# A change to a kernel

A Trainium2 kernel in raw Bass. Each change is traced through the code before it is run; then its result is given, and at the end why.

## The inputs

From the reference program:

~~~python
kernel_name = 'mk_hybrid_d1_jaxref_r4_1fb269'
~~~

The reference program's inputs, by name, type and shape:

~~~text
L0_attn_a_x: float32 [2, 2048, 256]
L0_attn_a_WQ: float32 [256, 256]
L0_attn_a_bQ: float32 [256]
L0_attn_a_WK: float32 [256, 256]
L0_attn_a_bK: float32 [256]
L0_attn_a_WV: float32 [256, 256]
L0_attn_a_bV: float32 [256]
L0_attn_a_WO: float32 [256, 256]
L0_attn_a_bO: float32 [256]
L0_attn_a_WQr: float32 [16, 16]
L0_attn_a_WKr: float32 [16, 16]
L0_attn_b_A_log: float32 [256, 16]
L0_attn_b_D_param: float32 [256]
L0_attn_b_W_bc: float32 [256, 32]
L0_attn_b_W_dt: float32 [256, 64]
L0_attn_b_W_dtproj: float32 [64, 256]
L0_attn_b_b_dtproj: float32 [256]
L0_ffn_router_w: float32 [64, 256]
L0_ffn_w_gate: float32 [64, 256, 192]
L0_ffn_w_up: float32 [64, 256, 192]
L0_ffn_w_down: float32 [64, 192, 256]
L0_ffn_ws_gate_up: float32 [256, 384]
L0_ffn_ws_down: float32 [192, 256]
~~~

## The kernel

This version passes the check below. Parts that the changes do not touch are left out, as marked.

~~~python
from contextlib import ExitStack
import numpy as np
import concourse.bass as bass
from concourse import mybir
F32 = mybir.dt.float32
BF16 = mybir.dt.bfloat16
I32 = mybir.dt.int32
U32 = mybir.dt.uint32
ALU = mybir.AluOpType
ACT = mybir.ActivationFunctionType
AX = mybir.AxisListType
P = 128
BATCH, SEQ, D = 2, 2048, 256
TOK = BATCH * SEQ
TILES = TOK // P
DC = D // P
HEADS, DK = 16, 16
GT = 4
GROUP = GT * P
GROUPS = TOK // GROUP
KT = SEQ // P
QC = SEQ // GROUP
LN_EPS = 1e-5
BANK = 512
EXPERTS, TOP, CAP, FF = 64, 8, 128, 192
FC, FP = 2, 96
# ... lines 27 to 34 stand in the diff
class Mem:
    def __init__(self, nc, ctx, tag):
        self.nc, self.ctx, self.tag = nc, ctx, tag
        self.sems = []
        ctx.callback(self.clear)
    def sb(self, name, shape, dt=F32):
        return self.ctx.enter_context(self.nc.sbuf_tensor(f"{self.tag}_{name}", shape, dt))
    def ps(self, name, shape, dt=F32):
        return self.ctx.enter_context(self.nc.psum_tensor(f"{self.tag}_{name}", shape, dt))
    def sem(self, name):
        self.sems.append(self.nc.alloc_semaphore(f"{self.tag}_{name}"))
# ... lines 46 to 59 left out
    def __init__(self, eng, turn, a=1, b=0, held=None):
        self.eng, self.turn, self.a, self.b = eng, turn, a, b
# ... lines 62 to 73 left out
def v(x):
    return x.value() if isinstance(x, Step) else x
def early(n, k):
    return isinstance(n, int) and n < k
def turns(eng, body, count, ring, first, last):
    assert (last - first) % ring == 0 and first >= 1
    for n in range(first):
        body(n, n % ring, n // ring, count - 1 - n)
    with eng.Fori(0, (last - first) // ring) as i:
        at = Step(eng, i)
        for n in range(first, first + ring):
            body(at * ring + n, n % ring, at + n // ring, count - last)
    for n in range(last, count):
        body(n, n % ring, n // ring, count - 1 - n)
def tile_of(x_sb, t):
    return x_sb[:, bass.ds(t, 1), :].rearrange("p a d -> p (a d)")
# ... lines 90 to 95 left out
def layer_norm_stats(dve, own, rows, stats, mom, var_ready):
    for j, x in enumerate(rows):
# ... lines 98 to 111 left out
def phase_qkv(nc, io, x_sb, v_sb, ident, q_dram, k_dram, sums, table):
    with ExitStack() as ctx:
# ... lines 114 to 126 left out
        xnT = m.sb("xnT", [P, 2, DC, GROUP])
        full = m.sb("full", [P, 2, GROUP])
        rest = m.sb("rest", [P, 2, GROUP])
        parts = m.sb("parts", [P, 2, 4, 3, GROUP], BF16)
        zeros = m.sb("zeros", [P, ROW])
        pT = m.ps("pT", [P, DC, BANK])
        pQK = m.ps("pQK", [P, 4, BANK])
        pV = m.ps("pV", [P, 2, BANK])
        w_in = m.sem("w_in")
        x_in = m.sem("x_in")
        consts = m.sem("consts")
# ... lines 138 to 162 left out
        FIRST, LAST = 2, GROUPS - 2
        @block.sync
        def _(sp):
# ... lines 166 to 168 left out
            def group(n, s, turn, ahead):
                b, col = v(n) // QC, (v(n) % QC) * GROUP
                for j in range(4):
                    sp.wait_ge(parts_ready, v(n * 4 + (j + 1)))
                    side, c2 = (q_dram, k_dram)[j // 2], j % 2
                    dst = side.rearrange("a (b r) n -> r a b n", b=BATCH)
                    sp.dma_start(dst[c2 * P:(c2 + 1) * P, :, bass.ds(b, 1), bass.ds(col, GROUP)]
                                 .rearrange("r a b n -> r a (b n)"), parts[:, s, j, :, :]).then_inc(stored[s], 16)
            turns(sp, group, GROUPS, 2, FIRST, LAST)
# ... lines 178 to 180 left out
        def _(pool):
# ... lines 182 to 197 left out
            turns(pool, group, GROUPS, 2, FIRST, LAST)
        @block.scalar
        def _(act):
# ... lines 201 to 207 left out
            for s in "qk":
                for h in range(P // DK):
                    act.dma_start(wr[s][DK * h:DK * h + DK, DK * h:DK * h + DK], ranks[s]).then_inc(blocks, 16)
# ... lines 211 to 235 left out
            turns(act, group, GROUPS, 2, FIRST, LAST)
            act.wait_ge(cleared, 16 * (len(sums) + 1))
        @block.vector
        def _(dve):
            for n, s in enumerate("qk"):
# ... lines 241 to 252 left out
            def norm(n):
                own = Chain(dve, dve_own, n * OWN_LN)
                rows = [tile_of(x_sb, v(n * GT) + j) for j in range(GT)]
                layer_norm_stats(dve, own, rows, stats, mom, var_ready)
                assert own.n == OWN_LN
# ... lines 258 to 260 left out
                for j in range(GT):
                    dve.tensor_scalar(xn[:, j, :], rows[j], mom[:, 4, j:j + 1], rstd[:, j:j + 1],
                                      ALU.subtract, ALU.mult).then_inc(xn_ready, 1)
            def group(n, s, turn, ahead):
# ... lines 265 to 275 left out
                b = v(n) // QC
                for j in range(2):
                    dve.wait_ge(v_done, v(n * 2 + (j + 1)))
                    kt = (v(n) % QC) * GT + 2 * j
                    dst = v_sb[:, bass.ds(b, 1), :, bass.ds(kt, 2), :]
                    dve.tensor_tensor(dst.rearrange("p b h t d -> p (b h) t d"),
                                      pV[:, j, :].rearrange("p (t h d) -> p h t d", t=2, h=HEADS),
                                      bv[:, :].rearrange("p (h a d) -> p h a d", h=HEADS, a=1)
                                      .to_broadcast([P, HEADS, 2, DK]), ALU.add).then_inc(v_out, 1)
            OWN_LN = 10
            norm(0)
            turns(dve, group, GROUPS, 2, FIRST, LAST)
            dve.wait_ge(v_out, 2 * GROUPS)
        @block.tensor
        def _(pe):
            pe.wait_ge(consts, 5)
            pe.wait_ge(w_in, 96)
            pe.wait_ge(blocks, 16 * 2 * (P // DK))
            for n, s in enumerate("qk"):
# ... lines 295 to 319 left out
            def group(n, s, turn, ahead):
                pe.wait_ge(xnT_ready, v(n + 1))
                for j in range(4):
                    side, c2 = "qk"[j // 2], j % 2
                    if not early(n, 1):
                        pe.wait_ge(part0_ready, v(n * 4 + (j - 3)))
                    for c in range(DC):
                        t = pe.matmul(pQK[:, j, :], wf[side][:, c, c2 * P:(c2 + 1) * P], xnT[:, s, c, :],
# ... lines 328 to 337 left out
                                          w_sb["v"][:, c, :], start=(c == 0), stop=(c == DC - 1))
                    t.then_inc(v_done, 1)
            turn_group(0)
            turns(pe, group, GROUPS, 2, FIRST, LAST)
def phase_attention(nc, v_sb, a_sb, q_dram, k_dram):
    SLOTS = 3
    NH = BATCH * HEADS
    STEPS = QC * KT
# ... lines 346 to 358 stand in the diff
        mx = m.sb("mx", [P, KT])
        nm = m.sb("nm", [P, SHIFT_ROWS, KT], BF16)
        nmT = m.sb("nmT", [SHIFT_ROWS * KT, P], BF16)
        identb = m.sb("identb", [P, P], BF16)
        comb = m.sb("comb", [P, QC, DK + 1])
# ... lines 364 to 374 stand in the diff
        acc_clear = m.sem("acc_clear")
        v_in = m.sem("v_in")
        row_scored = m.sem("row_scored")
        maxed = m.sem("maxed")
        col_scored = m.sem("col_scored")
        expd = m.sem("expd")
        summed = m.sem("summed")
# ... lines 382 to 387 left out
        nmT_ready = m.sem("nmT_ready")
        inverted = m.sem("inverted")
        normed = m.sem("normed")
        block = ctx.enter_context(nc.Block())
        def heads(eng, head, first=FIRST, last=LAST):
            for n in range(first):
                head(n, n % SLOTS, n // SLOTS, NH - 1 - n)
            with eng.Fori(0, (last - first) // SLOTS) as i:
                at = Step(eng, i)
                for n in range(first, first + SLOTS):
                    head(SLOTS * at + n, n % SLOTS, at + n // SLOTS, SLOTS)
            for n in range(last, NH):
# ... lines 400 to 411 stand in the diff
                for r in range(SHIFT_ROWS):
                    sp.dma_start(qs[s][PAIR_ROWS + r:PAIR_ROWS + r + 1, :].rearrange("a (t n) -> a t n", t=KT),
                                 nmT[KT * r:KT * r + KT, :]).then_inc(shift_in[s], 16)
            def head(n, s, turn, ahead):
                if ahead >= 2:
                    if not start(n):
                        sp.wait_ge(summed, v(GR * n - 1))
                    load(n + 2, (s + 2) % SLOTS)
                if ahead >= 1:
                    shift(n + 1, (s + 1) % SLOTS)
            load(0, 0)
            load(1, 1)
            shift(0, 0)
            heads(sp, head)
        @block.gpsimd
        def _(pool):
            make_identity(pool, identb[:, :], consts, 0)
            pool.memset(comb[:, :, :], 0.0).then_inc(consts, 1)
            for c in range(QC):
                pool.wait_ge(consts, 3 + c)
                pool.affine_select(out=comb[:, c, :], in_=comb[:, c, :], compare_op=ALU.not_equal, fill=1.0,
                                   base=-32 * c, pattern=[[-1, DK + 1]], channel_multiplier=1).then_inc(consts, 1)
            for s in range(SLOTS):
                pool.wait_ge(consts, 7 + 2 * s)
                pool.memset(ks[s][PAIR_ROWS:ROWS, :], 1.0).then_inc(consts, 1)
                pool.wait_ge(consts, 8 + 2 * s)
                pool.memset(vh[s][:, :, DK:DK + 1], 1.0).then_inc(consts, 1)
            pool.wait_ge(consts, 7 + 2 * SLOTS)
            def fetch(n, s):
                src = v_sb[:, :, :, :, :].rearrange("p b h t d -> p (b h) t d")[:, bass.ds(v(n), 1), :, :]
                pool.tensor_copy(vh[s][:, :, 0:DK], src.rearrange("p n t d -> p (n t) d")).then_inc(v_in, 1)
            def head(n, s, turn, ahead):
                if ahead >= 2:
                    if not start(n):
                        pool.wait_ge(summed, v(GR * n))
                    fetch(n + 2, (s + 2) % SLOTS)
            fetch(0, 0)
            fetch(1, 1)
            heads(pool, head)
        @block.scalar
        def _(act):
# ... lines 453 to 456 left out
                act.activation(acc_sb[:, :], pA[:, :], ACT.Copy).then_inc(acc_out, 1)
            def head(n, s, turn, ahead):
                for g in range(GR):
                    if not (start(n) and g < 2):
                        act.wait_ge(summed, v(GR * n + g - 1))
                    for j in range(HALF):
                        k = HALF * g + j
# ... lines 464 to 470 stand in the diff
        @block.vector
        def _(dve):
            dve.memset(pA[:, :], 0.0).then_inc(acc_clear, 1)
            def maxima(n, s, steps):
                for k in steps:
                    dve.wait_ge(row_scored, v(STEPS * n + k + 1))
                    dve.tensor_reduce(mx4[s][:, k // QC, k % QC:k % QC + 1], pR[:, (s + k) % 3, :],
                                      AX.X, ALU.max).then_inc(maxed, 1)
            def negate(n, s):
                dve.wait_ge(maxed, v(STEPS * n + STEPS))
                dve.tensor_reduce(mx[:, :], mx4[s][:, :, :], AX.X, ALU.max).then_inc(mx_ready, 1)
                dve.wait_ge(mx_ready, v(n + 1))
                dve.wait_ge(nm_turned, v(n))
                dve.tensor_scalar(nm[:, 0, :], mx[:, :], -1.0, None, ALU.mult).then_inc(nm_hi, 1)
                dve.wait_ge(nm_hi, v(n + 1))
                dve.scalar_tensor_tensor(out=nm[:, 1, :], in0=mx[:, :], scalar=-1.0, in1=nm[:, 0, :],
                                         op0=ALU.mult, op1=ALU.subtract).then_inc(nm_ready, 1)
            def send(n, s, turn_before, first=False):
                dve.wait_ge(nm_turned, v(n + 1))
                if not first:
                    dve.wait_ge(shift_in[(s + 2) % SLOTS], v(16 * SHIFT_ROWS * (turn_before + 1)))
                dve.tensor_copy(nmT[:, :], NT).then_inc(nmT_ready, 1)
            def normalise(n):
                dve.wait_ge(combined, v(n + 1))
                dve.reciprocal(rden[:, :, :], O[:, :, :, DK:DK + 1].rearrange("p t c a -> p c (t a)"))\
                   .then_inc(inverted, 1)
                dve.wait_ge(inverted, v(n + 1))
                dst = a_sb[:, :, :, :, :].rearrange("p b h t d -> p (b h) t d")[:, bass.ds(v(n), 1), :, :]
                dve.tensor_tensor(dst.rearrange("p n (c t) d -> p (n c) t d", c=QC),
                                  O[:, :, :, 0:DK].rearrange("p t c d -> p c t d"),
                                  rden[:, :, :].rearrange("p c (t a) -> p c t a", a=1).to_broadcast([P, QC, GT, DK]),
                                  ALU.mult).then_inc(normed, 1)
# ... lines 503 to 518 stand in the diff
            negate(0, 0)
            send(0, 0, 0, first=True)
            maxima(1, 1, range(LEAD))
            heads(dve, head)
            normalise(NH - 1)
            dve.wait_ge(normed, NH)
        @block.tensor
# ... lines 526 to 547 stand in the diff
                    if g == 0:
                        pe.wait_ge(v_in, v(n + 1))
                        if not start(n):
                            pe.wait_ge(acc_out, v(n))
                for j in range(QC * half, QC * half + QC):
                    t, c = (HALF * g + j) // QC, j % QC
                    mm = pe.matmul(pA[32 * c:32 * c + DK + 1, :], vh[s][:, t, :],
                                   probs[:, (HALF * g + j) % (2 * HALF), :],
# ... lines 556 to 574 stand in the diff
                if g > 0:
                    values(n, s, g - 1, half)
                elif not start(n):
# ... lines 578 to 606 stand in the diff
        wo = m.sb("wo", [P, DC, D])
        bo = m.sb("bo", [P, D])
        rows = m.sb("rows", [P, 2, GT, D])
        aT = m.sb("aT", [P, 2, DC, GROUP])
        pT = m.ps("pT", [P, DC, BANK])
        pO = m.ps("pO", [P, 2, BANK])
        w_in = m.sem("w_in")
        staged = m.sem("staged")
# ... lines 615 to 625 left out
        def _(pool):
            pool.wait_ge(w_in, 32)
            with pool.Fori(0, GROUPS) as g:
                rows_g = x_sb[:, bass.ds(g * GT, GT), :]
# ... lines 630 to 633 left out
        def _(act):
            def stage(n, s):
                if not early(n, 2):
                    act.wait_ge(turned, v(n - 1))
                src = a_sb[:, bass.ds(v(n) // QC, 1), :, bass.ds((v(n) % QC) * GT, GT), :]
                act.activation(rows[:, s, :, :].rearrange("p t (h d) -> p h t d", d=DK),
# ... lines 640 to 651 left out
        def _(dve):
            def group(n, s, turn, ahead):
                for j in range(2):
                    dve.wait_ge(made, v(n * 2 + (j + 1)))
                    dve.wait_ge(biased, v(n + 1))
                    pair = x_sb[:, bass.ds(v(n * GT) + 2 * j, 2), :]
                    dve.tensor_tensor(pair, pair, pO[:, j, :].rearrange("p (t d) -> p t d", t=2), ALU.add)\
# ... lines 659 to 662 left out
        def _(pe):
            pe.wait_ge(w_in, 32)
            def turn_group(n, s):
# ... lines 666 to 668 left out
                for c in range(DC):
                    for t in range(GT):
                        mm = pe.transpose(pT[:, c, t * P:(t + 1) * P], rows[:, s, t, c * P:(c + 1) * P], ident[:, :])
                mm.then_inc(turned, 1)
            def group(n, s, turn, ahead):
# ... lines 674 to 676 left out
                for j in range(2):
                    if not early(n, 1):
                        pe.wait_ge(added, v(n * 2 + (j - 1)))
                    for t in range(2):
                        for c in range(DC):
                            at = (2 * j + t) * P
                            mm = pe.matmul(pO[:, j, t * D:(t + 1) * D], aT[:, s, c, at:at + P], wo[:, c, :],
                                           start=(c == 0), stop=(c == DC - 1))
                    mm.then_inc(made, 1)
            turn_group(0, 0)
            turns(pe, group, GROUPS, 2, 2, GROUPS - 2)
def phase_route(nc, io, tag, x_sb, ident, table, order, xnT_all):
    G = 4
    N = TILES // G
    HT = TILES // 2
    with ExitStack() as ctx:
# ... lines 693 to 701 left out
        rows = m.sb("rows", [P, 2, G, ROW])
        xnT = m.sb("xnT", [P, DC, GROUP])
# ... lines 704 to 706 left out
        left = m.sb("left", [P, G, EXPERTS])
# ... lines 708 to 714 left out
        pT = m.ps("pT", [P, DC, BANK])
        pL = m.ps("pL", [P, 2, BANK])
        pV = m.ps("pV", [P, BANK])
        VT = pV[:, 0:2 * P]
        w_in = m.sem("w_in")
        consts = m.sem("consts")
# ... lines 721 to 740 left out
        FIRST, LAST = 2, N - 2
        @block.sync
        def _(sp):
            sp.dma_start(rw[:, :], io["router_w"]).then_inc(w_in, 16)
            dst = table[0:TOK, :].rearrange("(h t p) c -> p h t c", p=P, h=2)
            def group(n, s, turn, ahead):
                sp.wait_ge(weights, v(n + 1))
                for h in range(2):
                    sp.dma_start(dst[:, h, bass.ds(v(n * 2), 2), :], rows[:, s, 2 * h:2 * h + 2, :])\
                      .then_inc(stored[s], 16)
            turns(sp, group, N, 2, FIRST, LAST)
# ... lines 752 to 754 left out
        def _(pool):
# ... lines 756 to 760 left out
            turns(pool, group, N, 2, FIRST, LAST)
        @block.scalar
        def _(act):
            def copy_xnT(n):
# ... lines 765 to 768 left out
                act.activation(xnT_all[:, :, bass.ds(v(n * GROUP), GROUP)], pT[:, :, :], ACT.Copy).then_inc(kept, 1)
            def group(n, s, turn, ahead):
# ... lines 771 to 775 left out
                act.activation(ex[:, :, :], less[:, :, :], ACT.Exp).then_inc(exp_ready, 1)
            copy_xnT(0)
            turns(act, group, N, 2, FIRST, LAST)
            act.wait_ge(kept, N)
        @block.vector
        def _(dve):
# ... lines 782 to 790 left out
            def norm(n, s, turn):
# ... lines 792 to 794 left out
                for q in range(G):
                    dve.tensor_scalar(rows[:, s, q, 0:D], tile_of(x_sb, v(n * 2) + HT * (q // 2) + q % 2),
# ... lines 797 to 801 left out
            def group(n, s, turn, ahead):
# ... lines 803 to 821 left out
                for q in range(G):
                    own(dve.match_replace(left[:, q, :], top[:, q, :], lg[:, q, :], NEG))
                own.settle()
                own(dve.tensor_tensor(mask[:, :, :], left[:, :, :], lg[:, :, :], ALU.not_equal))
# ... lines 826 to 828 left out
                rk = rank[:, :].rearrange("p (h t) -> p h t", h=2)[:, :, bass.ds(v(n * 2), 2)]
# ... lines 830 to 841 left out
                assert own.n == OWN_ROUTE
                dve.tensor_tensor(rows[:, s, :, D:ROW], exm[:, :, :],
                                  rden[:, :].rearrange("p (g a) -> p g a", a=1).to_broadcast([P, G, EXPERTS]),
                                  ALU.mult).then_inc(weights, 1)
            def keep_order(n):
                dve.wait_ge(val_turned, v(n + 1))
                dve.tensor_copy(order[:, bass.ds(v(n * 256), 256)], VT).then_inc(val_out, 1)
            moments(0)
            norm(0, 0, 0)
            turns(dve, group, N, 2, FIRST, LAST)
# ... lines 852 to 855 left out
        def _(pe):
            pe.wait_ge(w_in, 16)
            for c in range(DC):
                mm = pe.transpose(pT[:, c, 0:EXPERTS], rw[:, c * P:(c + 1) * P], ident[0:EXPERTS, 0:EXPERTS])
            mm.then_inc(rw_turned, 1)
            pe.wait_ge(rwT_ready, 1)
            def turn_group(n, s):
# ... lines 863 to 865 left out
                for c in range(DC):
                    for q in range(G):
                        mm = pe.transpose(pT[:, c, q * P:(q + 1) * P], rows[:, s, q, c * P:(c + 1) * P], ident[:, :])
                mm.then_inc(turned, 1)
            def logits_of(n, s):
# ... lines 871 to 873 left out
                for q in range(G):
                    for c in range(DC):
                        mm = pe.matmul(pL[:, s, q * EXPERTS:(q + 1) * EXPERTS], xnT[:, c, q * P:(q + 1) * P],
                                       rwT[:, c, :], start=(c == 0), stop=(c == DC - 1))
                mm.then_inc(logits, 1)
            def group(n, s, turn, ahead):
# ... lines 880 to 885 left out
                for j in range(2):
                    mm = pe.transpose(VT[:, j * P:(j + 1) * P], val[:, j, :, :].rearrange("p h e -> p (h e)"),
                                      ident[:, :])
                mm.then_inc(val_turned, 1)
            turn_group(0, 0)
            logits_of(0, 0)
            turns(pe, group, N, 2, FIRST, LAST)
def phase_experts(nc, io, tag, x_sb, ident, order, xnT_all, table, sums):
    R = 6
    LEAD = 4
    HALF = 16 * R // 2
    G = 4
    N = TILES // G
    HT = TILES // 2
    with ExitStack() as ctx:
        m = Mem(nc, ctx, tag)
        firsts = m.sb("firsts", [P, CAP])
        both = m.sb("both", [EXPERTS, 2 * CAP])
# ... lines 904 to 911 left out
        s_gu = m.sb("s_gu", [FP, 2, 2 * FC, GROUP])
        s_hh = m.sb("s_hh", [FP, 2, FC, GROUP])
# ... lines 914 to 925 left out
        pX = m.ps("pX", [P, 2, BANK])
        pG = m.ps("pG", [P, 2, BANK])
        pY = m.ps("pY", [P, 2, BANK])
        pI = m.ps("pI", [P, BANK])
# ... lines 930 to 943 left out
        consts = m.sem("consts")
# ... lines 945 to 956 left out
        FIRST = R + 1
        LAST = FIRST + (EXPERTS - FIRST - LEAD) // R * R
        @block.sync
        def _(sp):
            sp.dma_start(s_wgu[:, :, :], io["ws_gate_up"].rearrange("(c p) n -> p c n", p=P)).then_inc(s_w_in, 16)
            sp.dma_start(s_wd[:, :, :], io["ws_down"].rearrange("(c p) n -> p c n", p=FP)).then_inc(s_w_in, 16)
            def expert(n, s, turn, ahead):
                if isinstance(n, int) and n == R:
# ... lines 965 to 968 left out
                for name, tile in (("w_gate", wg), ("w_up", wu)):
                    sp.dma_start(tile[:, s, :, :], io[name][bass.ds(v(n), 1), :, :]
                                 .rearrange("e (p c) f -> p (e c) f", c=DC)).then_inc(w_in[s], 16)
                sp.dma_start(wd[:, s, :, :], io["w_down"][bass.ds(v(n), 1), :, :]
                             .rearrange("e (p c) f -> p (e c) f", c=FC)).then_inc(w_in[s], 16)
            turns(sp, expert, EXPERTS, R, FIRST, LAST)
        @block.gpsimd
        def _(pool):
# ... lines 977 to 979 left out
            def shared_add(n):
                for h in range(2):
                    pool.wait_ge(s_y_ready, v(n * 2 + (h + 1)))
                    rows = x_sb[:, bass.ds(v(n * 2) + HT * h, 2), :]
                    pool.tensor_tensor(rows, rows, s_y[:, h, :].rearrange("p (t d) -> p t d", t=2), ALU.add)\
# ... lines 985 to 999 left out
            def gather(n, s, turn):
                pool.tensor_tensor(idx[s][:, :], ids[:, bass.ds(v(n), 1)], zero[:, :], ALU.add).then_inc(idx_ready, 1)
# ... lines 1002 to 1005 left out
                pool.indirect_dma_start(out=xg[s][:, :], out_offset=None, in_=table[:, :],
                                        in_offset=bass.IndirectOffsetOnAxis(ap=idx[s][:, 0:1], axis=0))\
                    .then_inc(x_in[s], 16)
            def expert(n, s, turn, ahead):
                if not early(n, 2):
                    pool.wait_ge(summed[s % 2], v(turn * HALF + 16 * (s // 2)))
                if ahead >= LEAD:
                    gather(n + LEAD, (s + LEAD) % R, turn + (s + LEAD) // R)
# ... lines 1014 to 1017 left out
                pool.indirect_dma_start(out=sums[s % 2][:, :],
                                        out_offset=bass.IndirectOffsetOnAxis(ap=idx[s][:, 0:1], axis=0),
# ... lines 1020 to 1060 left out
        def _(dve):
# ... lines 1062 to 1082 left out
            def weigh(n, s, turn):
                dve.wait_ge(down, v(n + 1))
                if not early(n, R):
                    dve.wait_ge(summed[s % 2], v(turn * HALF + (16 * (s // 2 + 1) - HALF)))
# ... lines 1087 to 1099 left out
        def _(pe):
            pe.wait_ge(s_w_in, 32)
            def shared_down(n, s, h):
# ... lines 1103 to 1105 left out
                for q in range(2):
                    for c in range(FC):
                        at = (2 * h + q) * P
                        mm = pe.matmul(pY[:, h, q * D:(q + 1) * D], s_hh[:, s, c, at:at + P], s_wd[:, c, :],
                                       start=(c == 0), stop=(c == FC - 1))
                mm.then_inc(s_down, 1)
            def shared(n, s, turn, ahead):
                for f in range(2 * FC):
                    if not early(n, 1):
                        pe.wait_ge(s_out, v(n * 4 + (f - 3)))
                    for c in range(DC):
                        mm = pe.matmul(s_bank[f], s_wgu[:, c, f * FP:(f + 1) * FP],
                                       xnT_all[:, c, bass.ds(v(n * GROUP), GROUP)],
                                       start=(c == 0), stop=(c == DC - 1))
                    mm.then_inc(s_gated, 1)
# ... lines 1121 to 1129 left out
            def turn_x(n, s, turn):
# ... lines 1131 to 1134 left out
                for c in range(DC):
                    mm = pe.transpose(pX[:, s % 2, c * P:(c + 1) * P], cols[:, c, :], ident[:, :])
                mm.then_inc(turned, 1)
            def down_product(n, s):
# ... lines 1139 to 1141 left out
                for c in range(FC):
                    mm = pe.matmul(pY[:, s % 2, 0:D], hh[:, s % 2, c * P:(c + 1) * P], wd[:, s, c, :],
                                   start=(c == 0), stop=(c == FC - 1))
                mm.then_inc(down, 1)
            def expert(n, s, turn, ahead):
# ... lines 1147 to 1152 left out
                for k, w in enumerate((wg, wu)):
                    cols = w[:, s, :, :].rearrange("p c (f k) -> p c k f", k=FC)
                    for f in range(FC):
                        for c in range(DC):
                            at = (FC * k + f) * P
                            mm = pe.matmul(pG[0:FP, s % 2, at:at + P], cols[:, c, f, :],
                                           xT[:, s % 2, c * P:(c + 1) * P], start=(c == 0), stop=(c == DC - 1))
                mm.then_inc(gated, 1)
# ... lines 1161 to 1165 left out
def phase_merge(nc, tag, x_sb, sums, out):
    with ExitStack() as ctx:
        m = Mem(nc, ctx, tag)
        part = m.sb("part", [P, 2, 2, GT, D])
# ... lines 1170 to 1173 left out
        FIRST, LAST = 2, GROUPS - 2
# ... lines 1175 to 1177 left out
        def _(sp):
            def load(n, s):
                if not early(n, 2):
                    sp.wait_ge(added, v((n - 1) * 2))
                for q in range(2):
                    src = sums[q][0:TOK, :].rearrange("(t p) d -> p t d", p=P)
                    sp.dma_start(part[:, s, q, :, :], group_of(src, n)).then_inc(s_in[s], 16)
# ... lines 1185 to 1194 left out
        def _(dve):
            def group(n, s, turn, ahead):
                dve.wait_ge(s_in[s], v(turn * 32 + 32))
                for q in range(2):
# ... lines 1199 to 1201 left out
                    dve.tensor_tensor(row, row, part[:, s, q, :, :], ALU.add).then_inc(added, 1)
# ... lines 1203 to 1213 left out
STATES, DT_RANK = 16, 64
BC = 2 * STATES
def phase_ssm_in(nc, io, tag, x_sb, sums, ident, xnT, delta, du, bc3, negA, dcol, sel, bc_dram):
    with ExitStack() as ctx:
# ... lines 1218 to 1223 left out
        part = m.sb("part", [P, 2, 2, GT, D])
# ... lines 1225 to 1249 left out
        consts = m.sem("consts")
# ... lines 1251 to 1273 left out
        FIRST, LAST = 2, GROUPS - 2
        def cols(a, n):
            at = bass.ds(v(n * GROUP), GROUP)
            return a[:, :, at] if len(a.shape) == 3 else a[:, at]
        @block.sync
        def _(sp):
            def load(n, s):
                if not early(n, 2):
                    sp.wait_ge(merged, v(n * 2 - 2))
                for q in range(2):
                    src = sums[q][0:TOK, :].rearrange("(t p) d -> p t d", p=P)
                    sp.dma_start(part[:, s, q, :, :], src[:, bass.ds(v(n * GT), GT), :]).then_inc(s_in[s], 16)
# ... lines 1286 to 1295 left out
            def group(n, s, turn, ahead):
# ... lines 1297 to 1299 left out
                sp.dma_start(bc_dram[:, bass.ds(v(n * GROUP), GROUP)], bc_row[:, s, :]).then_inc(row_stored[s], 16)
# ... lines 1301 to 1304 left out
        def _(pool):
            pool.memset(mhalf[:, :], -0.5).then_inc(consts, 1)
            pool.memset(sel[:, :, :], 0.0).then_inc(consts, 1)
# ... lines 1308 to 1312 left out
            def merge(n, s, turn):
                pool.wait_ge(s_in[s], v(turn * 32 + 32))
                rows = x_sb[:, bass.ds(v(n * GT), GT), :]
                for q in range(2):
                    if q:
                        pool.wait_ge(merged, v(n * 2 + 1))
                    pool.tensor_tensor(rows, rows, part[:, s, q, :, :], ALU.add).then_inc(merged, 1)
# ... lines 1320 to 1337 left out
        def _(act):
            act.wait_ge(w_in, 16 * 8)
            act.activation(alog[:, :, :], alog[:, :, :], ACT.Exp).then_inc(a_ready, 1)
# ... lines 1341 to 1343 left out
            def group(n, s, turn, ahead):
# ... lines 1345 to 1366 left out
                act.activation(e[:, :, :], size[:, :, :], ACT.Exp, scale=-1.0).then_inc(e_ready, 1)
# ... lines 1368 to 1430 left out
        def _(pe):
            pe.wait_ge(w_in, 16 * 8)
            def turn_group(n):
# ... lines 1434 to 1436 left out
                for c in range(DC):
                    for q in range(GT):
                        mm = pe.transpose(pT[:, c, q * P:(q + 1) * P], xn[:, q, c * P:(c + 1) * P], ident[:, :])
                mm.then_inc(turned, 1)
            def group(n, s, turn, ahead):
# ... lines 1442 to 1444 left out
                for c in range(DC):
                    mm = pe.matmul(pL[0:DT_RANK, :], wdt[:, c, :], cols(xnT, n)[:, c, :],
                                   start=(c == 0), stop=(c == DC - 1))
                mm.then_inc(projected, 1)
                if not early(n, 1):
                    pe.wait_ge(bc_ready, v(n * 2))
                for c in range(DC):
                    mm = pe.matmul(pB[0:3 * BC, :], wbc[:, c, :], cols(xnT, n)[:, c, :],
                                   start=(c == 0), stop=(c == DC - 1))
                mm.then_inc(projected, 1)
# ... lines 1455 to 1457 left out
                for c in range(DC):
                    mm = pe.matmul(pD[:, c, :], wdp[:, c * P:(c + 1) * P], low[:, :], start=True, stop=True)
                mm.then_inc(dt_done, 1)
# ... lines 1461 to 1464 left out
def phase_scan(nc, tag, ident, xnT, delta, du, bc3, negA, dcol, sel, bc_dram):
    SPAN = GROUP
    SPANS = SEQ // SPAN
    STEPS = SPANS * STATES
# ... lines 1469 to 1472 left out
    with ExitStack() as ctx:
# ... lines 1474 to 1483 left out
        consts = m.sem("consts")
# ... lines 1485 to 1505 left out
        def at(b, k):
# ... lines 1507 to 1530 left out
        def _(pool):
            for i, sem in enumerate(from_one):
# ... lines 1533 to 1548 left out
            def outputs(b, k):
# ... lines 1550 to 1552 left out
                before = hc_before(k)
                pool.wait_ge(summed, b * STEPS + ((0 if before is None else before + 1) + 1))
# ... lines 1555 to 1587 left out
        def _(dve):
# ... lines 1589 to 1600 left out
            def outputs(b, k):
# ... lines 1602 to 1604 left out
                before = hc_before(k)
                dve.wait_ge(summed, b * STEPS + ((0 if before is None else before + 1) + 1))
# ... lines 1607 to 1624 left out
        def _(pe):
# ... lines 1626 to 1631 left out
            def total(b, k):
# ... lines 1633 to 1639 left out
                for c in range(DC):
                    mm = pe.matmul(pY[:, c, :], ident[:, :], hc[hc_slot(k)][:, c, :],
                                   start=(n == 0), stop=(n == STATES - 1))
                mm.then_inc(summed, 1)
# ... lines 1644 to 1651 left out
def phase_ssm_out(nc, tag, x_sb, yT, ident):
    with ExitStack() as ctx:
# ... lines 1654 to 1662 left out
        def _(act):
            def pair(n, s, turn, ahead):
                if not early(n, 2):
                    act.wait_ge(turned, v(n - 1))
                act.activation(y[:, s, :, :], yT[:, :, bass.ds(v(n * 2 * P), 2 * P)], ACT.Copy).then_inc(staged, 1)
            turns(act, pair, PAIRS, 2, 2, PAIRS - 2)
        @block.vector
        def _(dve):
            def pair(n, s, turn, ahead):
                dve.wait_ge(turned, v(n + 1))
                rows = x_sb[:, bass.ds(v(n * 2), 2), :]
# ... lines 1674 to 1678 left out
        def _(pe):
            def pair(n, s, turn, ahead):
# ... lines 1681 to 1683 left out
                for t in range(2):
                    for c in range(DC):
                        mm = pe.transpose(pY[:, s, t * D + c * P:t * D + (c + 1) * P],
                                          y[:, s, c, t * P:(t + 1) * P], ident[:, :])
                mm.then_inc(turned, 1)
            turns(pe, pair, PAIRS, 2, 2, PAIRS - 2)
def state_space(nc, io, x_sb, sums, ident):
    with ExitStack() as ctx:
# ... lines 1692 to 1698 left out
        sel = m.sb("sel", [3 * BC, BC, P], BF16)
# ... lines 1700 to 1704 left out
    q_dram = nc.dram_tensor("query_parts", [3, BATCH * D, SEQ], BF16, kind="Internal").ap()
    k_dram = nc.dram_tensor("key_parts", [3, BATCH * D, SEQ], BF16, kind="Internal").ap()
    table = nc.dram_tensor("token_table", [TOK + P, ROW], F32, kind="Internal").ap()
    sums = [nc.dram_tensor(f"expert_sum{i}", [TOK + P, D], F32, kind="Internal").ap() for i in range(4)]
# ... lines 1709 to 1742 left out
~~~

## The check

Each version is built for the chip and then run in the instruction-level simulator with its race detector on. The run must end, and the outputs must be finite and agree with the reference within bounds. A version can fail by a data race, a semaphore race, a deadlock, NaN or inf, wrong values, a read of memory that it has not written, or a refusal by the build. The simulator fills memory that was never written with NaN and refuses most reads of bytes that still belong to an earlier tile.

## Change 1, to the kernel above

~~~diff
--- before.py
+++ after.py
@@ -27,8 +27,10 @@
 ROW = D + EXPERTS
 NEG = -3.0e38
 SPARE = TOK
-Q_PARTS = (0, 1, 2, 0, 1, 0)
-K_PARTS = (0, 0, 0, 1, 1, 2)
+Q_PARTS = (0, 1, 0, 1, 2, 0)
+K_PARTS = (0, 0, 1, 1, 0, 2)
+MAX_PARTS = 4
+MAX_ROWS = DK * MAX_PARTS
 PAIR_ROWS = DK * len(Q_PARTS)
 SHIFT_ROWS = 2
 ROWS = PAIR_ROWS + SHIFT_ROWS
@@ -346,13 +348,19 @@
     HALF = 8
     GR = STEPS // HALF
     LEAD = KT
-    LOADS = 2 * len(Q_PARTS)
+    LOADS = 2 * (len(Q_PARTS) + MAX_PARTS)
+    RING = 4
+    SIDE = STEPS - HALF
+    LEFT_OUT = (16, 32, 44)
+    PLACES = STEPS + 1 + len(LEFT_OUT)
     FIRST, LAST = 1, NH - 4
-    assert (LAST - FIRST) % SLOTS == 0 and STEPS % SLOTS == 1
+    assert (LAST - FIRST) % SLOTS == 0 and STEPS % SLOTS == 1 and PLACES % RING == 0
     with ExitStack() as ctx:
         m = Mem(nc, ctx, "att")
         qs = [m.sb(f"qs{s}", [ROWS, SEQ], BF16) for s in range(SLOTS)]
         ks = [m.sb(f"ks{s}", [ROWS, SEQ], BF16) for s in range(SLOTS)]
+        q2 = [m.sb(f"q2{s}", [P, SEQ], BF16) for s in range(SLOTS)]
+        k2 = [m.sb(f"k2{s}", [P, SEQ], BF16) for s in range(SLOTS)]
         vh = [m.sb(f"vh{s}", [P, KT, DK + 1]) for s in range(SLOTS)]
         probs = m.sb("probs", [P, 2 * HALF, GROUP])
         mx4 = [m.sb(f"mx4{s}", [P, KT, QC]) for s in range(SLOTS)]
@@ -364,11 +372,8 @@
         acc_sb = m.sb("acc_sb", [P, GROUP])
         rden = m.sb("rden", [P, QC, GT])
         pR = m.ps("pR", [P, 3, BANK])
-        pS = m.ps("pS", [P, 3, BANK])
+        pS = m.ps("pS", [P, RING, BANK])
         pA = m.ps("pA", [P, BANK])
-        pO = m.ps("pO", [P, BANK])
-        O = pO[:, 0:KT * (DK + 1)].rearrange("p (t c d) -> p t c d", c=QC, d=DK + 1)
-        NT = pO[0:SHIFT_ROWS * KT, 384:384 + P]
         qk_in = [m.sem(f"qk_in{s}") for s in range(SLOTS)]
         shift_in = [m.sem(f"shift_in{s}") for s in range(SLOTS)]
         consts = m.sem("consts")
@@ -400,12 +405,24 @@
                 head(n, n % SLOTS, n // SLOTS, NH - 1 - n)
         def start(n):
             return isinstance(n, int) and n == 0
+        def place(k):
+            return k + sum(k >= left for left in LEFT_OUT) + (k >= SIDE)
+        SIDE_PLACE = place(SIDE) - 1
+        STEP_AT = {place(k): k for k in range(STEPS)}
+        def bank(at):
+            return pS[:, at % RING, :]
+        O = bank(SIDE_PLACE)[:, 0:KT * (DK + 1)].rearrange("p (t c d) -> p t c d", c=QC, d=DK + 1)
+        NT = bank(SIDE_PLACE)[0:SHIFT_ROWS * KT, 384:384 + P]
         @block.sync
         def _(sp):
             def load(n, s):
-                for side, tile, sel in ((q_dram, qs[s], Q_PARTS), (k_dram, ks[s], K_PARTS)):
+                for side, tile, twin, sel in ((q_dram, qs[s], q2[s], Q_PARTS), (k_dram, ks[s], k2[s], K_PARTS)):
                     for r, part in enumerate(sel):
                         sp.dma_start(tile[DK * r:DK * r + DK, :],
+                                     side[part, bass.ds(v(n * DK), DK), :]).then_inc(qk_in[s], 16)
+                    for r, part in enumerate(sel[:MAX_PARTS]):
+                        at = MAX_ROWS + DK * r
+                        sp.dma_start(twin[at:at + DK, :],
                                      side[part, bass.ds(v(n * DK), DK), :]).then_inc(qk_in[s], 16)
             def shift(n, s):
                 sp.wait_ge(nmT_ready, v(n + 1))
@@ -464,7 +481,7 @@
                         if j == 1 and g == 1 and not start(n):
                             drain(n - 1)
                         act.wait_ge(col_scored, v(STEPS * n + k + 1))
-                        act.activation(probs[:, k % (2 * HALF), :], pS[:, (s + k) % 3, :], ACT.Exp,
+                        act.activation(probs[:, k % (2 * HALF), :], bank(place(k)), ACT.Exp,
                                        scale=float(DK) ** -0.5).then_inc(expd, 1)
             heads(act, head)
             drain(NH - 1)
@@ -503,16 +520,14 @@
             def head(n, s, turn, ahead):
                 s1, s2 = (s + 1) % SLOTS, (s + 2) % SLOTS
                 if ahead >= 1:
-                    maxima(n + 1, s1, range(LEAD, 2 * LEAD))
-                if not start(n):
-                    normalise(n - 1)
-                if ahead >= 1:
-                    maxima(n + 1, s1, range(2 * LEAD, STEPS))
+                    maxima(n + 1, s1, range(LEAD, STEPS))
                     negate(n + 1, s1)
                 if ahead >= 2:
                     maxima(n + 2, s2, range(LEAD // 2))
                 if ahead >= 1:
                     send(n + 1, s1, turn)
+                if not start(n):
+                    normalise(n - 1)
                 if ahead >= 2:
                     maxima(n + 2, s2, range(LEAD // 2, LEAD))
             maxima(0, 0, range(STEPS))
@@ -526,22 +541,43 @@
         def _(pe):
             pe.wait_ge(consts, 2 + 1 + 4 + 2 * SLOTS)
             pe.wait_ge(acc_clear, 1)
-            def row_score(n, s, turn, k, first=False):
+            def free_row(n, s, turn, k, first=False):
                 if k == 0:
                     pe.wait_ge(qk_in[s], v(16 * LOADS * (turn + 1)))
                 if not first:
                     pe.wait_ge(maxed, v(STEPS * n + k - 2))
+            def row_score(n, s, k):
+                q, kk = ((q2[s], k2[s]), (qs[s], ks[s]))[k % 2]
+                rows = (slice(MAX_ROWS, 2 * MAX_ROWS), slice(0, MAX_ROWS))[k % 2]
                 t, c = k // QC, k % QC
-                pe.matmul(pR[:, (s + k) % 3, :], qs[s][0:PAIR_ROWS, t * P:(t + 1) * P],
-                          ks[s][0:PAIR_ROWS, c * GROUP:(c + 1) * GROUP], start=True, stop=True).then_inc(row_scored, 1)
-            def col_score(n, s, turn, k):
+                pe.matmul(pR[:, (s + k) % 3, :], q[rows, t * P:(t + 1) * P],
+                          kk[rows, c * GROUP:(c + 1) * GROUP], start=True, stop=True).then_inc(row_scored, 1)
+            def free_bank(n, at):
+                before, n_before = at - RING, n
+                if before < 0:
+                    if start(n):
+                        return
+                    before, n_before = before + PLACES, n - 1
+                if before == SIDE_PLACE:
+                    if not start(n_before):
+                        pe.wait_ge(normed, v(n_before))
+                    if not (isinstance(n_before, int) and n_before == NH - 1):
+                        pe.wait_ge(nmT_ready, v(n_before + 2))
+                elif before in STEP_AT:
+                    pe.wait_ge(expd, v(STEPS * n_before + STEP_AT[before] + 1))
+                else:
+                    free_bank(n_before, before)
+            def free_col(n, s, turn, k):
                 if k == 0:
                     pe.wait_ge(shift_in[s], v(16 * SHIFT_ROWS * (turn + 1)))
-                if not (start(n) and k < 3):
-                    pe.wait_ge(expd, v(STEPS * n + k - 2))
+                free_bank(n, place(k))
+            def col_half(n, s, k, half):
                 c, t = k % QC, k // QC
-                pe.matmul(pS[:, (s + k) % 3, :], ks[s][:, t * P:(t + 1) * P],
-                          qs[s][:, c * GROUP:(c + 1) * GROUP], start=True, stop=True).then_inc(col_scored, 1)
+                rows = (slice(0, MAX_ROWS), slice(MAX_ROWS, ROWS))[half]
+                mm = pe.matmul(bank(place(k)), ks[s][rows, t * P:(t + 1) * P],
+                               qs[s][rows, c * GROUP:(c + 1) * GROUP], start=not half, stop=bool(half))
+                if half:
+                    mm.then_inc(col_scored, 1)
             def values(n, s, g, half):
                 if half == 0:
                     pe.wait_ge(expd, v(STEPS * n + HALF * (g + 1)))
@@ -556,19 +592,14 @@
                                    start=(t == 0), stop=(t == KT - 1), skip_group_check=True)
                 if half:
                     mm.then_inc(summed, 1)
-            def combine(n, last=False):
+            def combine(n):
                 pe.wait_ge(acc_out, v(n + 1))
-                if not start(n):
-                    pe.wait_ge(normed, v(n))
-                if not last:
-                    pe.wait_ge(nmT_ready, v(n + 2))
                 for t in range(GT):
                     mm = pe.matmul(O[:, t, :, :].rearrange("p c d -> p (c d)"), acc_sb[:, t * P:(t + 1) * P],
                                    comb[:, :, :].rearrange("p c d -> p (c d)"), start=True, stop=True)
                 mm.then_inc(combined, 1)
-            def turn_maxima(n, first=False):
+            def turn_maxima(n):
                 pe.wait_ge(nm_ready, v(n + 1))
-                pe.wait_ge(nmT_ready, v(n))
                 pe.matmul(NT, nm[:, :, :].rearrange("p r t -> p (r t)"), identb[:, :],
                           start=True, stop=True).then_inc(nm_turned, 1)
             def last_values(n, s, g, half):
@@ -578,29 +609,44 @@
                     values(n - 1, (s + 2) % SLOTS, GR - 1, half)
             def head(n, s, turn, ahead):
                 for g in range(GR):
-                    for j in range(HALF):
+                    for j in range(0, HALF, 2):
                         k = HALF * g + j
-                        col_score(n, s, turn, k)
+                        if k == SIDE:
+                            free_bank(n, SIDE_PLACE)
+                            if not start(n):
+                                combine(n - 1)
+                            if ahead >= 1:
+                                turn_maxima(n + 1)
                         over = (k + LEAD) // STEPS
-                        if ahead >= 1 + over:
-                            s_ahead = (s + 1 + over) % SLOTS
-                            row_score(n + 1 + over, s_ahead, turn + (s + 1 + over) // SLOTS, (k + LEAD) % STEPS)
-                        if j == 3:
-                            last_values(n, s, g, 0)
-                    if g == 1 and not start(n):
-                        combine(n - 1)
-                    last_values(n, s, g, 1)
-                    if g == 6 and ahead >= 1:
-                        turn_maxima(n + 1)
+                        rows = ahead >= 1 + over
+                        n_r, s_r, k_r = n + 1 + over, (s + 1 + over) % SLOTS, (k + LEAD) % STEPS
+                        turn_r = turn + (s + 1 + over) // SLOTS
+                        free_col(n, s, turn, k)
+                        col_half(n, s, k, 0)
+                        if rows:
+                            free_row(n_r, s_r, turn_r, k_r)
+                            row_score(n_r, s_r, k_r)
+                        free_col(n, s, turn, k + 1)
+                        col_half(n, s, k + 1, 0)
+                        col_half(n, s, k, 1)
+                        if rows:
+                            free_row(n_r, s_r, turn_r, k_r + 1)
+                            row_score(n_r, s_r, k_r + 1)
+                        col_half(n, s, k + 1, 1)
+                        if j % QC == 2:
+                            last_values(n, s, g, j // QC)
             for k in range(STEPS):
-                row_score(0, 0, 0, k, first=(k < 3))
+                free_row(0, 0, 0, k, first=(k < 3))
+                row_score(0, 0, k)
             turn_maxima(0)
             for k in range(LEAD):
-                row_score(1, 1, 0, k)
+                free_row(1, 1, 0, k)
+                row_score(1, 1, k)
             heads(pe, head)
             for half in range(2):
                 values(NH - 1, (NH - 1) % SLOTS, GR - 1, half)
-            combine(NH - 1, last=True)
+            pe.wait_ge(normed, NH - 1)
+            combine(NH - 1)
 def phase_attention_out(nc, io, x_sb, a_sb, ident):
     with ExitStack() as ctx:
         m = Mem(nc, ctx, "wo")
~~~

### Trace

1. Hunks in order.
 - Constants: Q_PARTS and K_PARTS reordered; MAX_PARTS=4, MAX_ROWS=64.
 - Attention header: LOADS=20, RING=4, SIDE=56, LEFT_OUT, PLACES=68; new SBUF `q2`, `k2`.
 - PSUM: `pS` grows to 4 banks and `pO` goes; O and NT move into bank(SIDE_PLACE).
 - `place`, `bank`, `STEP_AT` are added; `load` gains twin DMAs.
 - ScalarE reads `bank(place(k))`.
 - VectorE: normalise(n-1) moves behind send(n+1).
 - TensorE: row_score and col_score are split, free_bank is added, combine and turn_maxima move to k==56 and lose waits, last_values is called at j=2 and j=6.
 - Tail: waits on normed before combine.

2. Numerics. Old pairs: (0,0),(1,0),(2,0),(0,1),(1,1),(0,2). New: (0,0),(1,0),(0,1),(1,1),(2,0),(0,2), the same set. PAIR_ROWS stays 96 and ROWS 98. Row scores use only the first four pairs, so the maximum is slightly approximate. It serves as the softmax shift, carried in rows 96 and 97 for every column and in the denominator, so it cancels.

3. Space. PSUM: pR 3 + pS 4 + pA 1 = 8 banks, exactly full. SBUF grows by 6 × 4096 = 24 KiB. The printed attention tiles sum to about 87 KiB; x, v and a at 32 KiB each bring it to roughly 183 KiB of 208. The outer allocations are left out, but the margin is wide.

4. Are the new operands written before they are read? `row_score` with k even reads `q2[64:128]` and `k2[64:128]`; `load` writes `twin[at:at + DK]` at 64, 80, 96, 112, so every row read is written. Odd k reads rows 0:64 of qs and ks. The DMA count is 2·(6+4)=20, matching LOADS; `qk_in` is awaited at k==0 for the full 320·(turn+1). Rows 0:64 of the twins are neither written nor read. Both operands of each matmul start at the same partition, 0 or 64, which the Trainium skill's TensorE page allows. Half 1 has 34 rows from partition 64.

5. Is a slot reloaded too early? SP's load(n+2) waits `summed >= 8n-1`, that is values(n-1, 6, 1). That call comes at g=7, j=6, `j // QC`=1, after col_half(63,1) of head n-1. All column reads of the slot precede it on TensorE, and its row reads are older still. Ordered.

6. The place map. place(15)=15, place(16)=17, place(32)=34, place(44)=47, place(55)=58, place(56)=60, place(63)=67. Unused places are 16, 33, 46; the side is 59, bank 3. 68 is a multiple of 4, so banks continue across heads. Place 0 of head n gives before=64, k=60 of n-1: wait `expd >= 64(n-1)+61`. Place 3 gives 67, k=63. Place 20 (k=19) gives 16, unused, recursing to 12: expd of step 12. Place 37 recurses through 33 to 29, place 50 through 46 to 42. Each previous reader is awaited.

7. Could free_col(k+1), issued before col_half(k,1), wait on a step not yet scored? The closest cases are k+1=17 (place 18, needs step 14), k+1=33 (place 35, needs step 30), k+1=45 (place 48, needs step 42) and k+1=57 (place 61, needs step 54). All belong to earlier pairs. No cycle.

8. The side bank. At k=56, `free_bank(n, SIDE_PLACE)` gives before=55, step 52, waiting expd 64n+53. Then combine(n-1) writes O, columns 0 to 271, and turn_maxima(n+1) writes NT, columns 384 to 511. VectorE must not read bank 3 while TensorE writes there. In head n its next reader is send(n+1), which waits `nm_turned >= n+2`; matmuls complete in order, so combine is over too. normalise(n-1) now follows send. In that place its read of O cannot meet turn_maxima(n+1)'s write in the shared bank.

9. Reuse of bank 3: place 63 is k=59, before=59, waiting `normed >= n` and `nmT_ready >= n+2`. normalise(n-1) brings normed to n, send(n+1) brings nmT_ready to n+2. Head 0 skips normed, head 31 skips nmT_ready; both match what was issued. These replace the waits removed from combine and turn_maxima.

10. First trip: the prologue's turn_maxima(0) writes bank 3, and head 0 place 3 returns with no wait. Is NT read by then? PE at k==0 waits shift_in[0] >= 32; that DMA waits nmT_ready 1, which send(0) raises after copying NT. Ordered transitively.

11. Deadlock around k=56..63. Rows issued by then are n+2 rows 0..7, so VectorE passes `maxima(n + 2, s2, range(LEAD // 2))`. send needs nm_turned, given at k=56, and the shift_in of head n, already met at k=0. normalise needs combined n, which needs acc_out n from ScalarE's drain at g==1. Row 10 needs maxed 64(n+2)+8, met by rows 0..7, before the wait at k=59. Row 11 needs one more, after normalise. All progress. negate(n+1) needs maxima to 63, scored at k=47.

12. Values and probs. values(g-1) runs at j=2 and j=6 of group g. ScalarE's group g waits summed 8n+g-1, groups to g-2, issued in group g-1. At g=1, j=2, values(n,0) waits acc_out n; drain(n-1) follows exp of step 8, already scored, and needs summed 8n, issued at g=0, j=6. The drain's waits are left out, but its acc_sb overwrite follows combine through summed in TensorE order.

13. Row tiles. Could col_half(k,0) from rows 0..63 and col_half(k,1) from 64..97 write one bank together? The issue order is top k, bottom row score, top k+1, bottom k, top row score, bottom k+1. Starts and ends keep program order, and top k+1 starts only once the top tile is through k, so bottom k overlaps k+1 in another bank. Likewise bottom k+1 queues behind bottom k. Without row scores (n=31): top k, top k+1, bottom k, bottom k+1; again bottom k+1 waits for bottom k, which began with top k+1. The two open groups lie in different banks, so neither `start` clears the other's bits. Adjacent row scores use different pR banks, and row k+3 waits maxed.

14. col_scored rises only on half 1, in order k, k+1; ScalarE waits 64n+k+1. Both halves are done by then.

15. Last trip: n=31 issues combine(30) at k=56, then `pe.wait_ge(normed, NH - 1)` and combine(31). Bank 3's last column, k=63, is covered by values(31,7) waiting expd 64·32. normalise(31) follows. FIRST=1, LAST=28: the loop passes ahead=3, true for n up to 27.

16. Weighing: no fault was found. The riskiest new access is O and NT sharing ring bank 3, closed by `if before == SIDE_PLACE` with its normed and nmT_ready waits and by normalise placed after send. What remains is how strictly the race check takes the two row tiles of one bank. The forecast is a pass.

Verdict before the run: it passes the check (chance of passing: 83 in 100).

### Result

The version failed with a data race.

~~~text
PsumBankConflict: PSUM bank conflict (core 0): PE WRITE(att_pS) and the earlier PE WRITE(att_pS) both use PSUM bank 3, partitions 0-31, and nothing orders them: the earlier instruction is PE instruction #294 and engine PE is only synchronized with PE instructions through #291. PSUM collision: two Tensor Engine matmuls from different row tiles (stationary operands at SBUF partitions 0 and 64, tiling mode 64x128) write the same PSUM bank quadrant (partitions 0-127 and 0-127) without ordering. The PE array runs different row tiles of one tiling mode concurrently; on trn2 this is NRT error 1004 (PSUM_COLLISION) at 4 or more fp32 columns per matmul and silently wrong sums at 1-2 columns.
Prior Instruction I-6817 :  PE Matmult wait:S[att_shift_in0]>=32 out=[dt.float32@att_pS_set:[[2048, 128], [1, 512]]] in=[dt.bfloat16@att_qs0_set:[[2048, 64], [1, 512]], dt.bfloat16@att_ks0_set:[[2048, 64], [1, 128]]] start_tensor_calc=True stop_tensor_calc=False tile_size=(64, 128) tile_position=(0, 0) 
Current Instruction I-6821 :  PE Matmult out=[dt.float32@att_pS_set:[[2048, 128], [1, 512]]] in=[dt.bfloat16@att_qs0_set+131072:[[2048, 34], [1, 512]], dt.bfloat16@att_ks0_set+131072:[[2048, 34], [1, 128]]] start_tensor_calc=False stop_tensor_calc=True tile_size=(64, 128) tile_position=(64, 0)  update:S[att_col_scored]++1
~~~

## Trying a fix

The message names two TensorE writes to one bank: I-6817, stationary rows from 0, `start` set, and I-6821, rows from 64, `stop` set. These are the halves of step 0; `pR` fills banks 0 to 2, so `bank(place(0))` is PSUM bank 3. The change split each column product in `col_half`. Step 13 leans on queue position, but between top k and bottom k stand only a row score and top k+1, and no wait covers top k; PE is synchronized through #291, short of #294. By the Trainium skill's PSUM page, row tiles may not share a bank at once. Bottom k must wait for top k's completion. `col_scored` rises only on the bottom, so a separate count is needed. Waiting inside `col_half` covers every step and leaves top k+1 unordered beside bottom k. Row scores reuse a `pR` bank only after `maxed`.

~~~diff
--- before.py
+++ after.py
@@ -381,4 +381,5 @@
         v_in = m.sem("v_in")
         row_scored = m.sem("row_scored")
+        top_scored = m.sem("top_scored")
         maxed = m.sem("maxed")
         col_scored = m.sem("col_scored")
@@ -575,8 +576,12 @@
                 c, t = k % QC, k // QC
                 rows = (slice(0, MAX_ROWS), slice(MAX_ROWS, ROWS))[half]
+                if half:
+                    pe.wait_ge(top_scored, v(STEPS * n + k + 1))
                 mm = pe.matmul(bank(place(k)), ks[s][rows, t * P:(t + 1) * P],
                                qs[s][rows, c * GROUP:(c + 1) * GROUP], start=not half, stop=bool(half))
                 if half:
                     mm.then_inc(col_scored, 1)
+                else:
+                    mm.then_inc(top_scored, 1)
             def values(n, s, g, half):
                 if half == 0:
~~~

Top k raises `top_scored` to 64n+k+1, exactly what bottom k awaits, so the halves are ordered at every step, and `col_scored` then covers both. Top k+1 may raise the count before the wait, but it follows the counted increments in TensorE order, as with `row_scored`. The awaited matmul is always issued already, so no deadlock arises. One more semaphore is the cost. A later fault around the shared O and NT bank, not reached yet, is the main remaining risk. Chance of passing: 85 in 100.

The patched version passed the check.

The run confirms that making bottom k wait for top k's completion satisfies the check, though nothing was run on a chip. The patch cures the fault: it adds a real order, on a separate count. It gives up only overlap between the halves of one step and whatever queues behind the wait. Top k+1 lies between top k and bottom k for the first step of a pair; for the second, bottom k and, where row scores still run, a row score do.

## Why change 1 failed

The deciding rule is in the message and in the PSUM page named above: different row tiles may not write one bank at the same time, and software must order them. Before the change, one matmul over all `ROWS` partitions made each column product, so there were no halves to order. That page measures real collisions between row tiles; whether these two halves would overlap, with a top-tile matmul issued between them, was not run.

The trace in hindsight. Step 13 went wrong. It asked the right question and closed it with "top k+1 starts only once the top tile is through k, so bottom k overlaps k+1 in another bank". That is a timing inference. The Trainium skill's TensorE page says that matmuls start and end in program order, yet also that matmuls on different row groups run concurrently. Issue order therefore leaves room for two halves in flight at once, and a matmul placed between them is no wait for the first.

The printed code showed enough: in the failing version the first half of a step raised no semaphore, and no wait between the two halves depends on its completion or on that of a later matmul.

Step 16 names the residual doubt but ranks the side bank as riskier; the patched version passed with that bank's waits untouched. Step 4 checked the operands' start partitions without asking where the two tiles write. The counts in steps 6, 7 and 11 hold on recounting.

To carry over. When two matmuls run on different row tiles of TensorE, as the parts of a K-split accumulation may, check whether they write the same PSUM bank and quadrants. If so, and both run in one tiling mode, look for a wait or an explicit drain between them that can pass only once the first is complete, or for both on one row tile, and do not rely on issue order or on a matmul issued in between.
